# A change to a kernel

A Trainium2 kernel in raw Bass for eight cores. Each change is traced through the code before it is run; then its result is given, and at the end why.

## The inputs

From the reference program:

~~~python
kernel_name = 'mk_macaron_d1_jaxref_2048_098491'
def setup_inputs(seed: int = 0):
    np.random.seed(seed)
    _w = jnp.asarray
    def _L0_attn_setup():
        import jax, jax.numpy as jnp
        import numpy as np
        EMBED_DIM = 2048
        NUM_HEADS = 32
        HEAD_DIM = EMBED_DIM // NUM_HEADS
        BATCH = 2
        SEQ_LEN = 2048
        key = jax.random.key(seed)
        ks = jax.random.split(key, 5)
        scale = 1.0 / np.sqrt(EMBED_DIM)
        x = jax.random.normal(ks[0], (BATCH, SEQ_LEN, EMBED_DIM), dtype=jnp.float32)
        Wq = jax.random.normal(ks[1], (EMBED_DIM, EMBED_DIM), dtype=jnp.float32) * scale
        Wk = jax.random.normal(ks[2], (EMBED_DIM, EMBED_DIM), dtype=jnp.float32) * scale
        Wv = jax.random.normal(ks[3], (EMBED_DIM, EMBED_DIM), dtype=jnp.float32) * scale
        Wo = jax.random.normal(ks[4], (EMBED_DIM, EMBED_DIM), dtype=jnp.float32) * scale
        return {'x': x, 'Wq': Wq, 'Wk': Wk, 'Wv': Wv, 'Wo': Wo}
    _L0_attn_in = _L0_attn_setup()
    def _L0_ffn_setup():
        import jax, jax.numpy as jnp
        import numpy as np
        EPS = 1e-05
        NUM_BITS = 8
        def _round_ste(x):
            return x + jax.lax.stop_gradient(jnp.round(x) - x)
        def _clamp_ste(x, lo=-1.0, hi=1.0):
            return x + jax.lax.stop_gradient(jnp.clip(x, lo, hi) - x)
        def ternary_quantize(w):
            scale = jnp.maximum(jnp.mean(jnp.abs(w)), EPS)
            q = _clamp_ste(_round_ste(w / scale))
            return scale * q
        def quantized_relu2(x, num_bits=NUM_BITS, eps=EPS):
            x = jnp.square(jax.nn.relu(x))
            xmax = jnp.maximum(jnp.max(x, axis=-1, keepdims=True), eps)
            num_steps = 2 ** num_bits - 1
            return _round_ste(x / xmax * num_steps) / num_steps * xmax
        key = jax.random.key(seed)
        k1, k2, k3 = jax.random.split(key, 3)
        B, S, D = (4, 2048, 2048)
        H = 4 * D
        std = 0.5 * D ** (-0.5)
        x = jax.random.normal(k1, (B, S, D), dtype=jnp.float32)
        c_fc = jax.random.normal(k2, (D, H), dtype=jnp.float32) * std
        c_proj = jax.random.normal(k3, (D, H), dtype=jnp.float32) * std
        return {'x': x, 'c_fc': c_fc, 'c_proj': c_proj}
    _L0_ffn_in = _L0_ffn_setup()
    _d = {
        "L0_attn_x": _L0_attn_in["x"],
        "L0_attn_Wq": _L0_attn_in["Wq"],
        "L0_attn_Wk": _L0_attn_in["Wk"],
        "L0_attn_Wv": _L0_attn_in["Wv"],
        "L0_attn_Wo": _L0_attn_in["Wo"],
        "L0_ffn_c_fc": _L0_ffn_in["c_fc"],
        "L0_ffn_c_proj": _L0_ffn_in["c_proj"],
    }
    _x0 = _d["L0_attn_x"]
    _d["L0_attn_x"] = jax.random.normal(jax.random.fold_in(jax.random.key(seed), 1), (8, 2048, 2048), dtype=_x0.dtype)
    del _x0
    return _d
~~~

## The kernel

This version passes the check below. Parts that the changes do not touch are left out, as marked.

~~~python
import numpy as np
import concourse.bass as bass
import concourse.mybir as mybir
from concourse.bass_utils import run_bass_kernel_spmd
from concourse.alu_op_type import AluOpType as OP
F32 = mybir.dt.float32
BF16 = mybir.dt.bfloat16
FP16 = mybir.dt.float16
FP8 = mybir.dt.float8e4
AF = mybir.ActivationFunctionType
AX = mybir.AxisListType
S = 2048
D = 2048
H = 8192
LN_EPS = 1e-5
T_EPS = 1e-5
NELEM_W = float(D * H)
MAGIC = 12582912.0
RND = 8388608.0
# ... lines 20 to 31 stand in the diff
        self.first = tag == "A"
        def sem(name):
            return nc.alloc_semaphore(f"{tag}_{name}")
        self.v0 = 0 if self.first else 128
        self.u0 = 0 if self.first else 16
        self.h0 = 0 if self.first else 2
        if self.first:
            self.yT = [sem(f"yT{i}") for i in range(4)]
            self.ul = [sem(f"ul{i}") for i in range(2)]
            self.w1ld = [sem(f"w1ld{i}") for i in range(3)]
            self.xm_t = sem("xm_t")
            self.xm_rq = sem("xm_rq")
            self.xm_sq = sem("xm_sq")
            self.xm_d = sem("xm_d")
            self.xm_b = sem("xm_b")
            self.xm_ev = sem("xm_ev")
            self.z1 = sem("z1")
            self.z2 = sem("z2")
            self.z3 = sem("z3")
            self.ust = [sem(f"ust{i}") for i in range(3)]
            self.xl = [sem(f"xl{i}") for i in range(2)]
            self.xadd = sem("xadd")
            self.xst = [sem(f"xst{i}") for i in range(2)]
            self.mm1 = sem("mm1")
            self.relu = sem("relu")
            self.mx = sem("mx")
            self.mm2 = sem("mm2")
            self.ev2 = sem("ev2")
        else:
            self.yT, self.ul, self.w1ld = before.yT, before.ul, before.w1ld
            self.xm_t, self.xm_rq, self.xm_sq = before.xm_t, before.xm_rq, before.xm_sq
            self.xm_d, self.xm_b, self.xm_ev = before.xm_d, before.xm_b, before.xm_ev
            self.z1, self.z2, self.z3 = before.z1, before.z2, before.z3
        if self.first:
            self.wuld = [sem(f"wuld{i}") for i in range(6)]
            self.rx = [sem(f"rx{i}") for i in range(2)]
            self.vl = [sem(f"vl{i}") for i in range(3)]
        else:
            self.wuld, self.rx = before.wuld, before.rx
            self.vl = before.vl + [sem(f"vl{i}") for i in range(3, 7)]
        self.tT = sem("tT")
        self.wpe = sem("wpe")
        self.wsb = sem("wsb")
        self.wad = sem("wad")
        self.wrl = sem("wrl")
        self.wmx = sem("wmx")
        self.wust = [sem(f"wust{i}") for i in range(4)]
        self.sS = sem("sS")
        self.swd = sem("swd")
        self.swp = sem("swp")
        if not self.first:
            self.swst = [sem(f"swst{i}") for i in range(3)]
        self.vpe = sem("vpe")
        self.vsb = sem("vsb")
        self.vev = sem("vev")
        self.rst = [sem(f"rst{i}") for i in range(2)]
    def pairs1(self):
        return 16 if self.first else 32
    def blocks(self):
        return (2, 3) if self.first else (0, 1, 2, 3)
    def item0(self):
        return 64 if self.first else 0
    def bank1(self, role, n, xy):
        return 2 * ((role + (3 if self.first else 0) - n) % 4) + xy
    def bank2(self, role, m, xy):
        return 2 * ((role - m) % 4) + xy
    def w1slot(self, i):
        return (1, 0, 2)[i % 3] if self.first else i % 3
    def w1raw(self, i):
        return self.first or i < 16
    def w1count(self, i):
        before = 0 if self.first else (160, 192, 160)[self.w1slot(i)]
        return before + sum(32 if self.w1raw(k) else 16
                            for k in range(i + 1) if self.w1slot(k) == self.w1slot(i))
    def wulot(self, wi):
        return wi if wi < 2 else 2 + (wi - 2) % 4
    def wucount(self, wi):
        before = 0 if self.first else (16, 16, 224, 224, 208, 208)[self.wulot(wi)]
# ... lines 110 to 112 left out
        before = 0 if self.first or w % k > 2 else (608, 592, 592)[w % k]
# ... lines 114 to 128 left out
        return (0,) * 7
    return (2, 1, 1, 1, 2, 1, 1) if m % 2 == 0 else (2, 2, 2, 1, 0, 0, 0)
def yn_count(t):
    return t + 3 if t < 8 else (1, 2, 1, 2, 11, 12, 3, 4)[t - 8]
def g_tiles():
    items = []
    for cg in range(4):
        for i in range(4 * cg + 4):
            c0 = max(i * 128, cg * 512)
            items.append(("main", cg, i, c0, (cg + 1) * 512 - c0, "D" if i >= 4 * cg else "A"))
        done = [cg - 1] if cg else []
        for g in done + ([3] if cg == 3 else []):
            for j in range(4 * g, 4 * g + 4):
                for b in range(0, j, 4):
                    w = min(4, j - b)
                    eng = "A" if len(items) % 2 else "D"
                    items.append(("mirror", g, j, b * 128, w * 128, eng))
    return items
def build_program():
    nc = bass.Bass("TRN2", target_bir_lowering=False)
    x_h = nc.dram_tensor("x", [S, D], F32, kind="ExternalInput").ap()
    cfc_h = nc.dram_tensor("cfc", [16, 128, 8192], F32, kind="ExternalInput").ap()
    cpj_h = nc.dram_tensor("cpj", [16, 128, 8192], F32, kind="ExternalInput").ap()
    watt_h = nc.dram_tensor("watt", [16, 128, 8192], F32, kind="ExternalInput").ap()
    id_h = nc.dram_tensor("identin", [128, 128], F32, kind="ExternalInput").ap()
    out_h = nc.dram_tensor("out", [S, D], F32, kind="ExternalOutput").ap()
    w1d = nc.dram_tensor("w1d", [16, 128, 16384], FP8).ap()
    w2d = nc.dram_tensor("w2d", [28, 128, 8192], FP8).ap()
    u_d = nc.dram_tensor("u_d", [64, 128, 1024], FP16).ap()
    uw_d = nc.dram_tensor("uw_d", [4, 32, 128, 1024], FP16).ap()
    x1d = nc.dram_tensor("x1d", [S, D], F32).ap()
    x2d = nc.dram_tensor("x2d", [S, D], F32).ap()
    yd = nc.dram_tensor("yd", [S, D], FP16).ap()
    base = 17408
    def at(name, shape, dtype, off):
        return nc.alloc_sbuf_tensor_at(name, shape, dtype, offset=base + off)
    identf = at("identf", [128, 128], F32, 0)
    offm = at("offm", [128, 128], F32, 512)
    onesf = at("onesf", [128, 128], F32, 1024)
    identh = at("identh", [128, 128], FP16, 1536)
    vec = at("vec", [128, 256], F32, 1792)
    pmat = at("pmat", [128, 64], F32, 2816)
    bst = at("bst", [128, 8 * 24], F32, 3072)
    O_MB = 4 * KB
    O_Y0 = 12 * KB
    O_Y1 = 44 * KB
    O_ACC = 76 * KB
    O_W = 140 * KB
    O_Q = 172 * KB
    O_US = 188 * KB
    O_UL = 194 * KB
    O_Z = 198 * KB
    V_SB, V_INV, V_EPSQ, V_C, V_NMAGIC, V_PMAGIC = 0, 2, 4, 5, 6, 7
    V_MX, V_M2, V_RQ, V_SQ, V_T, V_SC = 16, 32, 48, 64, 80, 96
    V_MV, V_VAR, V_STD, V_RS, V_NB, V_TT = 112, 128, 136, 144, 152, 160
    V_DG, V_NM, V_SUM, V_RSUM, V_PART = 168, 184, 200, 216, 232
    LATE = 92
    def col(c, n=1):
        return vec[:, c:c + n]
    mb = [at(f"mb{h}", [128, 1024], F32, O_MB + h * 4 * KB) for h in range(2)]
    yTA = [at(f"yTA{h}", [128, 16 * 1024], FP16, o) for h, o in enumerate((O_Y0, O_Y1))]
    aP = [at(f"aP{h}", [128, 16 * 1024], FP16, o) for h, o in enumerate((O_Y0, O_Y1))]
    acc = at("acc", [128, 8 * 2048], F32, O_ACC)
    xs = [at(f"xs{i}", [128, 2048], F32, O_ACC + i * 8 * KB) for i in range(4)]
    ys = [at(f"ys{i}", [128, 2048], FP16, O_ACC + (32 + 4 * i) * KB) for i in range(4)]
    wp = [at(f"wp{i}", [128, 2048], F32, O_W + i * 8 * KB) for i in range(4)]
    qs = [at(f"qs{i}", [128, 8192], FP8, O_Q + i * 8 * KB) for i in range(2)]
    us = [at(f"us{i}", [128, 1024], FP16, o)
          for i, o in enumerate((O_US, O_US + 2 * KB, O_US + 4 * KB, O_Q + 14 * KB))]
    ul = [at(f"ul{i}", [128, 1024], FP16, O_UL + i * 2 * KB) for i in range(2)]
    zz = [at(f"zz{i}", [128, 1024], F32, O_Z + i * 4 * KB) for i in range(2)]
    tT = [at(f"tT{i}", [128, 8 * 512], FP16, O_ACC + i * 8 * KB) for i in range(3)]
    w1 = [at(f"w1{i}", [128, 14336], FP8, o)
          for i, o in enumerate((O_Q, O_ACC + 24 * KB, O_ACC + 38 * KB))]
    keep = [at(f"keep{i}", [128, 2048], F32, O_Y1 + i * 8 * KB) for i in range(4)]
    junk = [at(f"junk{i}", [128, 2048], BF16, O_ACC + (56 + 4 * i) * KB) for i in range(2)]
# ... lines 205 to 210 stand in the diff
    t3x = at("t3x", [128, 4096], FP8, O_W + 16 * KB)
    sS = [at(f"sS{i}", [128, 16 * 256], FP16, o)
          for i, o in enumerate((O_W, O_Q, O_W + 16 * KB))]
    wu = [at(f"wu{i}", [128, 8192], FP8, o)
          for i, o in enumerate((O_W + 8 * KB, O_W + 24 * KB, O_ACC, O_ACC + 8 * KB,
                                 O_ACC + 16 * KB, O_ACC + 24 * KB))]
    acw = at("acw", [128, 4 * 2048], F32, O_ACC + 32 * KB)
    xr = [at(f"xr{i}", [128, 2048], F32, o) for i, o in enumerate((O_MB, O_Z))]
    vl = [at(f"vl{i}", [128, 1024], FP16, o)
          for i, o in enumerate((O_UL, O_UL + 2 * KB, O_US + 4 * KB, O_W + 8 * KB, O_W + 10 * KB,
                                 O_W + 12 * KB, O_W + 14 * KB))]
    yna = at("yna", [128, 8 * 2048], FP16, O_Y0)
# ... lines 223 to 229 stand in the diff
    def ynat(t):
        return yna[:, t * 2048:(t + 1) * 2048] if t < 8 else ynb[t - 8][:]
    G16 = at("G16", [128, 16 * 2048], FP16, O_ACC)
    Pm = [at(f"Pm{i}", [128, 8 * 2048], BF16, o) for i, o in enumerate((O_W, O_Y0))]
    wsm = at("wsm", [128, 16 * 2048], BF16, O_ACC)
    Mm = [at(f"Mm{i}", [128, 8 * 2048], BF16, o) for i, o in enumerate((O_W, O_Y0))]
    Nm = at("Nm", [128, 16 * 2048], BF16, O_ACC)
    wb = [at(f"wb{i}", [128, 8192], BF16, O_Y1 + i * 16 * KB) for i in range(2)]
    wst = [at(f"wst{i}", [128, 2048], F32, O_Q + i * 8 * KB) for i in range(2)]
    xt = [at(f"xt{i}", [128, 2048], F32, O_W + i * 8 * KB) for i in range(3)]
    y2 = [at(f"y2{i}", [128, 2048], FP16, O_W + (24 + 4 * i) * KB) for i in range(2)]
    yTt = [at(f"yTt{i}", [128, 2048], FP16, o)
           for i, o in enumerate((O_Z, O_Z + 4 * KB, O_US, O_US + 4 * KB))]
    ps = nc.alloc_psum_tensor("ps", [128, 4096], F32)
    def bank(b, n=512):
        return ps[:, b * 512:b * 512 + n]
    A = Ffn(nc, "A")
    Cc = Ffn(nc, "C", A)
# ... lines 248 to 254 stand in the diff
    s_qst = [sem(f"qst{i}") for i in range(2)]
    s_sign2 = sem("sign2")
    s_tq = sem("tq")
    s_t3 = sem("t3")
    s_q2st = [sem(f"q2st{i}") for i in range(3)]
    s_tst = [sem(f"tst{i}") for i in range(TQ)]
    s_xr = [sem(f"xr{i}") for i in range(2)]
    s_xs = [sem(f"xs{i}") for i in range(4)]
    s_lv = sem("lv")
    s_ls = sem("ls")
    s_lc = sem("lc")
    s_ynorm = sem("ynorm")
    s_turn = sem("turn")
    s_part = sem("part")
    s_tot = sem("tot")
    s_scale = sem("scale")
    s_yn = sem("yn")
    s_yv = sem("yv")
    s_yd = [sem(f"yd{i}") for i in range(2)]
    g_pe = sem("g_pe")
    g_evA = sem("g_evA")
    g_evD = sem("g_evD")
    s_wst = [sem(f"wst{i}") for i in range(2)]
    s_cva = sem("cva")
    s_wo = sem("wo")
    s_wv = sem("wv")
    p_pe = sem("p_pe")
    p_ev = sem("p_ev")
    sc_pe = sem("sc_pe")
    sc_mx = sem("sc_mx")
    sc_exp = sem("sc_exp")
    sc_rs = sem("sc_rs")
    m_pe = sem("m_pe")
    m_ev = sem("m_ev")
    n_pe = sem("n_pe")
    n_ev = sem("n_ev")
    s_yTt = [sem(f"yTt{i}") for i in range(4)]
    s_xt = [sem(f"xt{i}") for i in range(3)]
    s_x2 = [sem(f"x2{i}") for i in range(3)]
    o_pe = sem("o_pe")
    o_ev = sem("o_ev")
    s_y2 = sem("y2")
    GT = g_tiles()
    g_val = []
    counts = {"A": 0, "D": 0}
    g_after = {}
    for it in GT:
        counts[it[5]] += 1
        g_val.append(counts[it[5]])
        if it[0] == "main":
            g_after[it[1]] = dict(counts)
    g_total = dict(counts)
    def pe_mm1_slab(te, s):
        if s == 0:
            for i in range(4):
                te.wait_ge(A.yT[i], 32)
        for jl in range(4):
            for tb in range(2):
                n = s * 8 + jl * 2 + tb
                if n >= NBANK:
                    te.wait_ge(A.mx, n - NBANK + 1)
                for dc in range(16):
                    if jl % 2 == 0 and tb == 0 and dc % 8 == 0:
                        te.wait_ge(s_sign, 4 * s + jl + dc // 8 + 1)
                    o = ((1, 2), (0, 3))[jl // 2][dc // 8] * 2048 + (dc % 8) * 256 + (jl % 2) * 128
                    i = te.matmul(bank(n % NBANK), qs[s % 2][:, o:o + 128],
                                  yTA[0][:, dc * 1024 + tb * 512:dc * 1024 + (tb + 1) * 512],
                                  start=(dc == 0), stop=(dc == 15))
                i.then_inc(A.mm1, 1)
    def pe_w1_pair(te, F, h, i, n, mid):
        slab = w1[F.w1slot(i)]
        y = yTA[h]
        d0 = [y[:, c * 1024:(c + 1) * 1024] for c in range(16)]
        def moving(op, c):
            if op == 0:
                return d0[c][:, 0:512]
# ... lines 331 to 412 left out
    def pe_mm2_slab(te, kp, dp):
        i2 = kp * 4 + dp
        te.wait_ge(s_sign2, 8 * (i2 + 1))
        for tc in range(8):
# ... lines 417 to 419 left out
            elif n2 < 4:
                te.wait_ge(A.wad, 92)
            elif n2 < NBANK:
# ... lines 423 to 433 left out
    def pe_w2_pair(te, F, m, mid):
# ... lines 435 to 447 left out
        for k, (op, role, fresh) in enumerate(SLOTS):
            wi = m * 7 + k
            for xy in range(2):
                if xy == 0:
                    te.wait_ge(F.wuld[F.wulot(wi)], F.wucount(wi))
                if k == 0 and xy == 0:
# ... lines 454 to 457 left out
                    elif not F.first:
                        te.wait_ge(F.wad, 6 * (last - 1 + m) + 6)
                    elif m == 1:
                        te.wait_ge(A.ev2, 128)
                if k == 1:
                    if m >= 1:
                        te.wait_ge(F.vev, 14 * (m - 1) + 7 + xy)
                    elif not F.first:
# ... lines 466 to 474 left out
                if k == 3:
                    if m >= 1:
                        te.wait_ge(F.vev, 14 * (m - 1) + 13 + xy)
                    elif not F.first:
# ... lines 479 to 603 left out
                    te.wait_ge(p_ev, n - 7)
                for k in range(16):
                    i = te.matmul(bank(n % 8), G16[:, k * 2048 + dc * 128:k * 2048 + (dc + 1) * 128],
                                  wb[fq % 2][:, k * 512:(k + 1) * 512],
                                  start=(k == 0), stop=(k == 15))
                i.then_inc(p_pe, 1)
    def pe_scores(te):
        te.wait_ge(p_ev, 64)
        for ec in range(16):
            if ec % 4 == 0:
                te.wait_ge(s_cva, 16 + 4 * (ec // 4 + 1))
            if ec >= 2:
                te.wait_ge(sc_exp, ec - 1)
            wq = wb[(ec // 4) % 2]
            for ft in range(4):
                for dc in range(16):
                    i = te.matmul(bank((ec % 2) * 4 + ft),
                                  wq[:, dc * 512 + (ec % 4) * 128:dc * 512 + (ec % 4 + 1) * 128],
                                  Pm[dc // 8][:, (dc % 8) * 2048 + ft * 512:
                                              (dc % 8) * 2048 + (ft + 1) * 512],
                                  start=(dc == 0), stop=(dc == 15))
            i.then_inc(sc_pe, 1)
    def pe_m(te):
        te.wait_ge(sc_exp, 15)
        for gq in range(4):
            for fc in range(16):
                n = gq * 16 + fc
                if n == 4:
                    te.wait_ge(sc_exp, 16)
                if n >= 8:
                    te.wait_ge(m_ev, n - 7)
                for ec in range(16):
                    if fc == 0:
                        te.wait_ge(s_wo, gq * 16 + ec + 1)
                    if n == 0 and ec == 15:
                        te.wait_ge(sc_exp, 16)
                    i = te.matmul(bank(n % 8), wsm[:, ec * 2048 + fc * 128:ec * 2048 + (fc + 1) * 128],
                                  wb[gq % 2][:, ec * 512:(ec + 1) * 512],
                                  start=(ec == 0), stop=(ec == 15))
                i.then_inc(m_pe, 1)
    def pe_n(te):
        te.wait_ge(m_ev, 64)
        for dq in range(4):
            te.wait_ge(s_wv, 4 * (dq + 1))
            for dl in range(4):
                for gq in range(4):
                    n = (dq * 4 + dl) * 4 + gq
                    if n >= 8:
                        te.wait_ge(n_ev, n - 7)
                    for fc in range(16):
                        i = te.matmul(bank(n % 8),
                                      wb[dq % 2][:, fc * 512 + dl * 128:fc * 512 + (dl + 1) * 128],
                                      Mm[fc // 8][:, (fc % 8) * 2048 + gq * 512:
                                                  (fc % 8) * 2048 + (gq + 1) * 512],
                                      start=(fc == 0), stop=(fc == 15))
                    i.then_inc(n_pe, 1)
    def pe_o(te):
        te.wait_ge(n_ev, 64)
        for t in range(16):
            te.wait_ge(s_yTt[t % 4], 16 * (t // 4 + 1))
            for gq in range(4):
                n = t * 4 + gq
                if n >= 8:
                    te.wait_ge(o_ev, n - 7)
                for dc in range(16):
                    i = te.matmul(bank(n % 8), yTt[t % 4][:, dc * 128:(dc + 1) * 128],
                                  Nm[:, dc * 2048 + gq * 512:dc * 2048 + (gq + 1) * 512],
                                  start=(dc == 0), stop=(dc == 15))
                i.then_inc(o_pe, 1)
    def tensor_program(te):
        pe_ffn(te, A)
        pe_gram(te)
        pe_p(te)
        pe_scores(te)
        pe_m(te)
        pe_n(te)
# ... lines 680 to 689 stand in the diff
                se.wait_ge(s_wfree, k - 1)
        se.activation(out=out[:], in_=piece(k)[:], func=AF.Abs, bias=0.0, scale=1.0,
                      accum_out=pmat[:, p:p + 1]).then_inc(s_wfree, 1)
    def act_sign(se, k, u):
        s = u // 4
        done = 4 * s + ORD.index(u % 4) + 1
        se.wait_ge(s_r, done)
        if u % 4 == ORD[0] and s >= 2:
            se.wait_ge(A.mm1, 8 * (s - 1))
            se.wait_ge(s_qst[s % 2], 16 * (s // 2))
        i = se.activation(out=qs[s % 2][:, (u % 4) * 2048:(u % 4 + 1) * 2048], in_=piece(k)[:],
                          func=AF.Sign, bias=col(V_NMAGIC), scale=1.0, saturate=False)
        i.then_inc(s_sign, 1)
# ... lines 703 to 709 stand in the diff
                      bias=col(V_PMAGIC), scale=col(V_INV + 1)).then_inc(s_r, 1)
    def act_sign2(se, k):
        i2 = k // 8
        se.wait_ge(s_r, 64 + k + 1)
        if k % 8 == 0:
            if i2 == 0:
                se.wait_ge(A.wpe, 14 * 14)
            if i2 == 2:
                se.wait_ge(s_wfree, 192)
            if i2 >= 3:
                se.wait_ge(A.mm2, 8 * (i2 - 2))
                se.wait_ge(s_tq, 3 * ((i2 - 3) // 2 + 1))
                se.wait_ge(s_t3, (i2 - 3) // 2 + 1)
                se.wait_ge(s_q2st[i2 % 3], q2count(i2 - 3))
        if i2 == 1 and k % 8 == 6:
            se.wait_ge(A.wust[3], 16 * 16)
        se.activation(out=qs2[i2 % 3][:, (k % 8) * 1024:(k % 8 + 1) * 1024], in_=wp2[k % 4][:],
                      func=AF.Sign, bias=col(V_NMAGIC), scale=1.0,
                      saturate=False).then_inc(s_sign2, 1)
    def q2count(i2):
        return 16 * sum(2 - i % 2 for i in range(i2 % 3, i2 + 1, 3))
    def act_relu(se, n):
        w = n // 2
        if n % 2 == 0 and w >= 3:
            se.wait_ge(A.ust[w % 3], 16 * (w // 3))
        se.wait_ge(A.mm1, n + 1)
        se.activation(out=us[w % 3][:, (n % 2) * 512:(n % 2 + 1) * 512], in_=bank(n % NBANK),
                      func=AF.Relu, bias=0.0, scale=1.0).then_inc(A.relu, 1)
    def act_w1_copy(se, F, n, q):
        k = (0, 1, 2)[q // 2]
        xy = q % 2
        se.wait_ge(F.wpe, 14 * n + 2 * k + xy + 1)
        if n >= 1:
            se.wait_ge(F.wmx, 8 * (n - 1) + q + 1)
            se.wait_ge(F.wrl, 8 * (n - 1) + q + 1)
        elif not F.first and q == 0:
            se.wait_ge(o_pe, 64)
        role = (RA, RC, RA)[k]
        se.activation(out=sb1[q][:], in_=bank(F.bank1(role, n, xy)), func=AF.Copy, bias=0.0,
                      scale=1.0).then_inc(F.wsb, 1)
    def act_w1_relu(se, F, n, q):
        k, xy = q // 2, q % 2
        jl = xy + (0, 2, 0, 2)[k]
        half = (0, 1, 1, 0)[k]
        if k in (0, 1):
            if n >= 1:
                se.wait_ge(F.wust[jl], 16 * n)
            elif F.first and jl < 3:
                se.wait_ge(A.ust[jl], 16 * (22, 21, 21)[jl])
            elif F.first:
                se.wait_ge(s_qst[1], 128)
        if k < 3:
            se.wait_ge(F.wad, 6 * n + q + 1)
            src = sb1[(0, 1, 2, 3, 4, 5)[q]][:]
        else:
            se.wait_ge(F.wpe, 14 * n + 13 + xy)
            src = bank(F.bank1(RA, n, xy))
        se.activation(out=us[jl][:, half * 512:(half + 1) * 512], in_=src, func=AF.Relu,
                      bias=0.0, scale=1.0).then_inc(F.wrl, 1)
    def act_w2_copy(se, F, m, q):
        k = q // 2
        xy = q % 2
        se.wait_ge(F.vpe, 14 * m + 2 * k + xy + 1)
        if m >= 1:
            se.wait_ge(F.vev, 14 * (m - 1) + q + 1)
        elif q == 0:
            if F.first:
                se.wait_ge(s_q2st[1], q2count(13))
                se.wait_ge(s_tq, 21)
                se.wait_ge(s_t3, 7)
                for i in (0, 1, 3):
                    se.wait_ge(F.wust[i], 16 * 16)
            else:
                for i in range(4):
                    se.wait_ge(F.wust[i], 16 * 32)
        role = (RA, RC, RA)[k]
        se.activation(out=sb2[q][:], in_=bank(F.bank2(role, m, xy)), func=AF.Copy, bias=0.0,
                      scale=1.0).then_inc(F.vsb, 1)
    def act_square(se, F, v):
        se.wait_ge(F.z1, F.v0 + v + 1)
        se.activation(out=zz[v % 2][:], in_=zz[v % 2][:], func=AF.Square, bias=0.0,
                      scale=1.0).then_inc(F.z2, 1)
    def act_xmax_sqrt(se, F, h):
        se.wait_ge(F.xm_rq, F.h0 + h + 1)
        se.activation(out=col(V_SQ + h * 8, 8), in_=col(V_RQ + h * 8, 8), func=AF.Sqrt,
                      bias=0.0, scale=1.0).then_inc(F.xm_sq, 1)
# ... lines 796 to 798 left out
        se.activation(out=mb[h][:], in_=ps[:, lo * 512:lo * 512 + 1024], func=AF.Copy, bias=0.0,
                      scale=1.0).then_inc(F.xm_ev, 1)
# ... lines 801 to 803 left out
        se.activation(out=col(V_STD + half * 4, 4), in_=col(V_VAR + half * 4, 4), func=AF.Sqrt,
                      bias=0.0, scale=1.0).then_inc(s_ls, 1)
# ... lines 806 to 821 left out
        se.dma_start(out=xr[t % 2][:], in_=x1d[t * 128:(t + 1) * 128, :]).then_inc(s_xr[t % 2], 16)
# ... lines 823 to 827 left out
        se.activation(out=ynat(t), in_=xr[t % 2][:], func=AF.Identity, bias=col(V_NB + t),
                      scale=col(V_RS + t)).then_inc(s_yn, 1)
# ... lines 830 to 845 left out
    def act_ffn(se, F):
# ... lines 847 to 917 left out
        early = 0
        for m in range(pairs):
# ... lines 920 to 922 left out
            def squares(q):
                nonlocal v, late, early
# ... lines 925 to 935 left out
                if first and m >= 6 and q >= 3:
                    act_norm1_early(se, early)
                    if early < 6:
                        act_xr(se, early + 2)
                    early += 1
# ... lines 941 to 1005 left out
        act_ffn(se, Cc)
    def dve_rstd(ve, c, n, o):
        std, var = col(V_STD + c, n), col(V_VAR + c, n)
        rs, tt = col(V_RS + o, n), col(V_TT + c, n)
        ve.reciprocal(out=rs, in_=std)
        ve.drain()
        ve.tensor_mul(out=tt, in0=rs, in1=rs)
        ve.drain()
        ve.tensor_mul(out=tt, in0=tt, in1=var)
        ve.drain()
        ve.tensor_scalar(out=tt, in0=tt, scalar1=-0.5, scalar2=1.5, op0=OP.mult, op1=OP.add)
        ve.drain()
        ve.tensor_mul(out=rs, in0=rs, in1=tt)
        ve.drain()
        mean = vec[:, V_MV + 2 * c:V_MV + 2 * (c + n)].rearrange("p (n k) -> p n k", k=2)[:, :, 0]
        return ve.scalar_tensor_tensor(out=col(V_NB + o, n), in0=mean, scalar=-1.0, in1=rs,
                                       op0=OP.mult, op1=OP.mult)
    def dve_aggr(ve, c, b):
        ve.bn_aggr(out=vec[:, V_MV + 2 * c:V_MV + 2 * c + 2], in_=bst[:, b * 24:(b + 1) * 24])
    def dve_var(ve, c, n):
        var = vec[:, V_MV + 2 * c:V_MV + 2 * (c + n)].rearrange("p (n k) -> p n k", k=2)[:, :, 1]
        return ve.tensor_scalar(out=col(V_VAR + c, n), in0=var, scalar1=LN_EPS, scalar2=None,
                                op0=OP.add)
    def dve_ln0_stats(ve, j):
        for t in (2 * j, 2 * j + 1):
            ve.wait_ge(s_xs[t % 4], 16 * (t // 4 + 1))
            for c in range(4):
                ve.bn_stats(out=bst[:, (t % 2) * 24 + c * 6:(t % 2) * 24 + c * 6 + 6],
                            in_=xs[t % 4][:, c * 512:(c + 1) * 512])
        ve.drain()
        dve_aggr(ve, 0, 0)
        dve_aggr(ve, 1, 1)
        ve.drain()
        dve_var(ve, 0, 2).then_inc(s_lv, 1)
    def dve_ln0_norm(ve, j):
        ve.wait_ge(s_ls, j + 1)
        dve_rstd(ve, 0, 2, 0)
        ve.drain()
        for t in (2 * j, 2 * j + 1):
            if t >= 4:
                ve.wait_ge(A.yT[t % 4], 16 * (t // 4))
            ve.tensor_scalar(out=ys[t % 4][:], in0=xs[t % 4][:], scalar1=col(V_RS + t % 2),
                             scalar2=col(V_NB + t % 2), op0=OP.mult,
                             op1=OP.add).then_inc(s_ynorm, 1)
    def dve_turn0(ve, t):
        ve.wait_ge(s_turn, t + 1)
        dst = yTA[0][:].rearrange("p (k c) -> p k c", c=1024)
        for b in range(4):
            ve.tensor_copy(out=dst[:, 4 * b:4 * b + 4, t * 128:(t + 1) * 128],
                           in_=bank((t % 2) * 4 + b).rearrange("p (k c) -> p k c", c=128)
                           ).then_inc(A.yT[t % 4], 4)
    def dve_mean(ve, wi):
        ve.wait_ge(s_wfree, 64 if wi == 0 else 192)
        ve.tensor_reduce(out=col(V_PART + wi), in_=pmat[:], axis=AX.X, op=OP.add).then_inc(s_part, 1)
    def dve_scale(ve, wi):
        ve.wait_ge(s_tot, wi + 1)
        sb = col(V_SB + wi)
        ve.tensor_scalar(out=sb, in0=mean_at(wi), scalar1=1.0 / NELEM_W,
                         scalar2=T_EPS, op0=OP.mult, op1=OP.max)
        ve.drain()
        ve.reciprocal(out=col(V_INV + wi), in_=sb)
        ve.drain()
        if wi == 0:
            ve.tensor_mul(out=col(V_C), in0=sb, in1=sb)
            ve.drain()
            ve.reciprocal(out=col(V_EPSQ), in_=col(V_C))
            ve.drain()
            i = ve.tensor_scalar(out=col(V_EPSQ), in0=col(V_EPSQ), scalar1=T_EPS, scalar2=None,
                                 op0=OP.mult)
        else:
            ve.tensor_mul(out=col(V_C), in0=col(V_C), in1=sb)
            ve.drain()
            i = ve.tensor_scalar(out=col(V_C), in0=col(V_C), scalar1=0.5 / 255.0, scalar2=None,
                                 op0=OP.mult)
        i.then_inc(s_scale, 1)
        ve.drain()
    def dve_round_w(ve, k, u):
# ... lines 1083 to 1089 stand in the diff
        ve.wait_ge(A.relu, n + 1)
        m = mb[0][:, (n % 2) * 512:(n % 2 + 1) * 512]
        if n < 2:
            i = ve.tensor_scalar(out=m, in0=bank(n % NBANK), scalar1=0.0, scalar2=None, op0=OP.max)
        else:
            ve.wait_ge(A.mx, n - 1)
            i = ve.tensor_tensor(out=m, in0=bank(n % NBANK), in1=m, op=OP.max)
        i.then_inc(A.mx, 1)
    def mean_at(wi):
        b = 6 if wi == 0 else A.bank1(RD, 13, 0)
        return ps[:, b * 512:b * 512 + 1]
    def scan_bank(F, h):
        if F.first:
            return F.bank1(RD, 1, 0) if h == 0 else 0
        return F.bank1(RD, 17, 0) if h == 0 else F.bank2(RD, 1, 0)
    def spread_bank(F, h):
        if F.first:
            return F.bank1(RD, 4, 0) if h == 0 else 0
        return F.bank1(RD, 20, 0) if h == 0 else F.bank2(RD, 3, 0)
    def dve_w1_add(ve, F, n, q):
        k, xy = q // 2, q % 2
        slot = (6, 8, 10)[k] + xy
        role = (RB, RA, RC)[k]
        ve.wait_ge(F.wpe, 14 * n + slot + 1)
        own = (0, 2, 4)[k] + xy
        ve.wait_ge(F.wsb, 6 * n + own + 1)
        ve.tensor_tensor(out=sb1[own][:], in0=bank(F.bank1(role, n, xy)), in1=sb1[own][:],
                         op=OP.add).then_inc(F.wad, 1)
    def dve_w1_max(ve, F, n, q):
        h = 1 if F.first else n // 16
        k, xy = q // 2, q % 2
        half = (0, 1, 1, 0)[k]
        m = mb[h][:, half * 512:(half + 1) * 512]
        if k < 3:
            ve.wait_ge(F.wad, 6 * n + q + 1)
            src = sb1[q][:]
        else:
            ve.wait_ge(F.wrl, 8 * n + q + 1)
            src = bank(F.bank1(RA, n, xy))
        if n % 16 == 0 and q in (0, 2):
            i = ve.tensor_scalar(out=m, in0=src, scalar1=0.0, scalar2=None, op0=OP.max)
        else:
            ve.wait_ge(F.wmx, 8 * n + q)
            i = ve.tensor_tensor(out=m, in0=src, in1=m, op=OP.max)
        i.then_inc(F.wmx, 1)
    def dve_w1_t(ve, F, h, q):
        yv = yTA[h][:].rearrange("p (k c) -> p k c", c=1024)
        b11, b12 = yv[:, 0:8, 0:512], yv[:, 0:8, 512:1024]
        b21, b22 = yv[:, 8:16, 0:512], yv[:, 8:16, 512:1024]
        t0 = 0 if F.first else 4 * h
        tv = [t[:].rearrange("p (k c) -> p k c", c=512) for t in tT]
        if q == 0:
            out, x, y = tv[0], b12, b11
        if q == 1:
            ve.wait_ge(F.tT, t0 + 1)
            out, x, y = tv[1], b22, tv[0]
        if q == 2:
            out, x, y = tv[2], b22, b12
        if q == 3:
            ve.wait_ge(F.tT, t0 + 3)
            out, x, y = b12, b21, tv[1]
        if not F.first and h == 1 and q < 3:
            ve.wait_ge(F.wpe, 14 * 15 + (4, 6, 10)[q])
        ve.tensor_tensor(out=out, in0=x, in1=y, op=OP.subtract).then_inc(F.tT, 1)
    def dve_w1_pair(ve, F, n, fill):
        fill(0)
        for k in range(3):
            for xy in range(2):
                dve_w1_add(ve, F, n, 2 * k + xy)
            for xy in range(2):
                dve_w1_max(ve, F, n, 2 * k + xy)
            fill(k + 1)
        for xy in range(2):
            dve_w1_max(ve, F, n, 6 + xy)
    def dve_w1_s(ve, F, i):
        slab = w1[F.w1slot(i)]
        a11, a12, a22, s1, s2, s3, a21 = [slab[:, b * 2048:(b + 1) * 2048] for b in range(7)]
        ve.wait_ge(F.w1ld[F.w1slot(i)], F.w1count(i))
        ve.tensor_tensor(out=s1, in0=a21, in1=a22, op=OP.add, saturate=False).then_inc(F.swd, 1)
        ve.wait_ge(F.swd, 2 * i + 1)
        ve.tensor_tensor(out=s2, in0=s1, in1=a11, op=OP.subtract,
                         saturate=False).then_inc(F.swd, 1)
        ve.tensor_tensor(out=s3, in0=a11, in1=a21, op=OP.subtract,
                         saturate=False).then_inc(F.swp, 1)
        ve.wait_ge(F.swd, 2 * i + 2)
        ve.wait_ge(F.swp, 2 * i + 1)
        ve.tensor_tensor(out=a21, in0=a12, in1=s2, op=OP.subtract,
                         saturate=False).then_inc(F.swp, 1)
    def dve_tq(ve, pr, q):
# ... lines 1179 to 1203 left out
        if pr == 0 and q < 2:
            ve.wait_ge(s_wfree, 192)
        elif q == 1:
            ve.wait_ge(s_tst[1], 32 * pr)
        ve.tensor_tensor(out=tq[q % 2][:], in0=x, in1=y, op=OP.subtract,
                         saturate=False).then_inc(s_tq, 1)
# ... lines 1210 to 1213 left out
        ve.tensor_reduce(out=mx, in_=ps[:, lo * 512:lo * 512 + 1024].rearrange("p (t k) -> p t k", k=128),
                         axis=AX.X, op=OP.max)
        ve.drain()
        ve.tensor_mul(out=m2, in0=mx, in1=mx)
        ve.drain()
        ve.tensor_scalar(out=m2, in0=m2, scalar1=col(V_EPSQ), scalar2=None, op0=OP.max)
        ve.drain()
        ve.reciprocal(out=rq, in_=m2)
        ve.drain()
        ve.tensor_scalar(out=rq, in0=rq, scalar1=255.0, scalar2=None,
                         op0=OP.mult).then_inc(F.xm_rq, 1)
# ... lines 1225 to 1227 left out
        ve.reciprocal(out=tt, in_=sq)
        ve.drain()
        ve.tensor_mul(out=tt, in0=tt, in1=rq)
        ve.drain()
        ve.tensor_add(out=tt, in0=tt, in1=sq)
        ve.drain()
        ve.tensor_scalar(out=tt, in0=tt, scalar1=0.5, scalar2=None, op0=OP.mult)
# ... lines 1235 to 1240 left out
        ve.tensor_scalar(out=col(V_SC + h * 8, 8), in0=col(V_M2 + h * 8, 8), scalar1=col(V_C),
                         scalar2=None, op0=OP.mult)
# ... lines 1243 to 1261 left out
        ve.tensor_tensor(out=zz[v % 2][:].rearrange("p (k c) -> p k c", c=512),
                         in0=ld[:].rearrange("p (k c) -> p k c", c=512), in1=m,
                         op=OP.mult).then_inc(F.z1, 1)
    def dve_round_a(ve, F, v):
        g, jl = v // 16, v % 16
        ve.wait_ge(F.z2, F.v0 + v + 1)
        if F.first:
            if jl == 0:
                if g == 0:
                    ve.wait_ge(F.mm1, 128)
                elif g == 1:
                    ve.wait_ge(F.wpe, 14 * 16)
                elif g < 6:
# ... lines 1275 to 1277 left out
        elif jl == 0:
# ... lines 1279 to 1282 left out
        ve.tensor_scalar(out=aP[g % 2][:, jl * 1024:(jl + 1) * 1024], in0=zz[v % 2][:],
                         scalar1=RND, scalar2=RND, op0=OP.add,
                         op1=OP.subtract).then_inc(F.z3, 1)
# ... lines 1286 to 1316 left out
        ve.tensor_tensor(out=out, in0=x, in1=y, op=op).then_inc(F.sS, 1)
# ... lines 1318 to 1330 left out
        ve.scalar_tensor_tensor(out=a, in0=bank(PLAIN2[n2 % NBANK]), scalar=col(V_SC + tc),
                                in1=a, op0=OP.mult, op1=OP.add).then_inc(A.ev2, 1)
# ... lines 1333 to 1340 left out
        ve.tensor_tensor(out=a, in0=a, in1=xq[b % 2][:], op=OP.add).then_inc(A.xadd, 1)
    def dve_w2_ev(ve, F, m, e):
# ... lines 1343 to 1357 left out
        else:
# ... lines 1359 to 1361 left out
            elif kg == 1:
                ve.wait_ge(F.vev, 14 * (m - 2) + e + 1)
            src = bank(F.bank2((RB, RA, RC, RA)[e // 2 - 3], m, xy))
        ve.scalar_tensor_tensor(out=a, in0=src, scalar=sc, in1=a, op0=OP.mult,
                                op1=OP.add).then_inc(F.vev, 1)
# ... lines 1367 to 1643 left out
        ve.tensor_copy(out=identh[:], in_=identf[:])
        ve.tensor_scalar(out=offm[:], in0=identf[:], scalar1=-1.0, scalar2=1.0, op0=OP.mult,
                         op1=OP.add)
# ... lines 1647 to 1664 left out
        to = w2d[(kp // 2 * 2 + np_) * 7:(kp // 2 * 2 + np_) * 7 + 7]
# ... lines 1666 to 1675 left out
            gp.wait_ge(s_tq, 3 * pr + 2)
            gp.dma_start(out=to[2][:, c:c + 4096], in_=tq[1][:]).then_inc(s_tst[1], 16)
            gp.wait_ge(s_tq, 3 * pr + 3)
            gp.dma_start(out=to[6][:, c:c + 4096], in_=tq[0][:]).then_inc(s_tst[0], 16)
            gp.wait_ge(s_t3, pr + 1)
            if pr < 7:
                gp.dma_start(out=to[4][:, c:c + 4096], in_=tq[1][:]).then_inc(s_tst[1], 16)
            else:
                gp.dma_start(out=to[4][:, c:c + 4096], in_=t3x[:]).then_inc(s_tst[0], 16)
    def pool_w1_s(gp, F, i):
        slab = w1[F.w1slot(i)]
        if not F.first:
            gp.wait_ge(F.swp, 2 * i + 2)
            gp.dma_start(out=w1d[i][:, 8192:16384],
                         in_=slab[:, 6144:14336]).then_inc(F.swst[i % 3], 16)
    def pool_x1(gp, dp, g):
        gp.wait_ge(A.ev2, 96 + 8 * dp + 4 * g + 4)
        rows = x1d[g * 512:(g + 1) * 512, dp * 512:(dp + 1) * 512]
        src = acc[:].rearrange("p (t c) -> p t c", c=2048)[:, 4 * g:4 * g + 4, dp * 512:(dp + 1) * 512]
        gp.dma_start(out=rows.rearrange("(t p) c -> p t c", p=128), in_=src).then_inc(A.xst[g], 16)
    def pool_y(gp, t):
        gp.wait_ge(s_yv if t in (10, 11, 14, 15) else s_yn, yn_count(t))
        gp.dma_start(out=yd[t * 128:(t + 1) * 128, :], in_=ynat(t)).then_inc(s_yd[t % 2], 16)
    def pool_ffn(gp, F, dst):
        n = 0
        if F.first:
            for s in range(16):
                gp.wait_ge(s_sign, 4 * (s + 1))
                gp.dma_start(out=w1d[s][:, 0:8192], in_=qs[s % 2][:]).then_inc(s_qst[s % 2], 16)
                if s == 15:
                    pool_w1_s(gp, F, 0)
                for jl in range(4):
                    pool_u(gp, s * 4 + jl)
        for n in range(F.pairs1()):
            if n < 15:
                pool_w1_s(gp, F, n + 1)
            for jl in range(4):
                pool_uw(gp, F, n, jl)
        if F.first:
            for i2 in range(16):
                pool_q2(gp, i2)
                if i2 >= 12:
                    for g in range(2):
                        pool_x1(gp, i2 - 12, g)
        for m in range(4 * len(F.blocks())):
            if (m // 2) % 2 == 0:
                continue
            tb = F.blocks()[m // 4]
            np_ = m % 2
            if F.first and m >= 6:
                for t in range(4 * (m - 6), 4 * (m - 5)):
                    pool_y(gp, t)
            for tile in range(4):
                gp.wait_ge(F.vev, 14 * m + 11 + tile)
                t = tb * 4 + tile
                gp.dma_start(out=dst[t * 128:(t + 1) * 128, np_ * 1024:(np_ + 1) * 1024],
                             in_=acw[:, tile * 2048 + np_ * 1024:tile * 2048 + (np_ + 1) * 1024]
                             ).then_inc(F.rst[np_], 16)
            if F.first and np_:
                for tile in range(4):
                    pool_y(gp, tb * 4 + tile)
    def pool_program(gp):
        pool_ffn(gp, A, x1d)
        for t in range(16):
            if t == 15:
                pool_w1_s(gp, Cc, 0)
            gp.wait_ge(o_ev, 4 * (t + 1))
            gp.dma_start(out=x2d[t * 128:(t + 1) * 128, :],
                         in_=xt[t % 3][:]).then_inc(s_x2[t % 3], 16)
        pool_ffn(gp, Cc, out_h)
    def piece_src(k):
        src = cfc_h if k < 128 else cpj_h
        k %= 128
        sl = 15 - k // 4 if k < 64 else (k - 64) // 4
        return src[sl, :, (k % 4) * 2048:(k % 4 + 1) * 2048]
    def sp_piece(sy, k):
# ... lines 1752 to 1760 stand in the diff
        if t == 8:
            sy.wait_ge(s_wfree, 64)
        sy.dma_start(out=xs[t % 4][:], in_=x_h[t * 128:(t + 1) * 128, :]).then_inc(s_xs[t % 4], 16)
    def sp_turn(sy, F, src, t):
        dst = yTA[t // 8][:].rearrange("p (k c) -> p k c", c=1024)[:, :, (t % 8) * 128:(t % 8 + 1) * 128]
        sy.dma_start(out=dst, in_=src[:], transpose=True).then_inc(F.yT[t % 4], 16)
    def sp_turn0(sy, t):
        sy.wait_ge(s_ynorm, t + 1)
        if t == 8:
            sy.wait_ge(s_sign, 8)
        sp_turn(sy, A, ys[t % 4], t)
    def sp_piece2(sy, k):
        if k >= 4:
            sy.wait_ge(s_sign2, k - 3)
        else:
            sy.wait_ge(s_wfree, 192)
        sy.dma_start(out=wp2[k % 4][:],
                     in_=cpj_h[k // 8, :, (k % 8) * 1024:(k % 8 + 1) * 1024]
                     ).then_inc(s_wld[k % 4], 16)
    def sp_w1(sy, F, i):
        slot = F.w1slot(i)
        if F.first:
            if i == 0:
                sy.wait_ge(s_ynorm, 16)
            if i == 2:
                for q in range(4):
                    sy.wait_ge(F.yT[q], 64)
            if i == 1:
                sy.wait_ge(A.mm1, 128)
                for q in range(2):
                    sy.wait_ge(s_qst[q], 128)
            sy.wait_ge(s_qst[i % 2], 16 * (i // 2 + 1))
        elif i == 0:
            sy.wait_ge(s_wv, 16)
        elif i < 3:
            sy.wait_ge(o_pe, 64)
        if i >= 3:
            sy.wait_ge(F.wpe, 14 * (i - 2))
            if not F.first and i - 3 < 16:
                sy.wait_ge(F.swst[i % 3], 16 * ((i - 3) // 3 + 1))
        if F.w1raw(i):
            sy.dma_start(out=w1[slot][:, 12288:14336],
                         in_=w1d[i][:, 0:2048]).then_inc(F.w1ld[slot], 16)
            sy.dma_start(out=w1[slot][:, 0:6144],
                         in_=w1d[i][:, 2048:8192]).then_inc(F.w1ld[slot], 16)
            return
        sy.wait_ge(F.swst[(i - 16) % 3], 16 * ((i - 16) // 3 + 1))
        sy.dma_start(out=w1[slot][:],
                     in_=w1d[i - 16][:, 2048:16384]).then_inc(F.w1ld[slot], 16)
    def sp_u(sy, F, v):
        k = 2 if v < NUL else len(F.vl)
        w = v - NUL
        if v < NUL:
            if v >= 2:
                sy.wait_ge(F.z1, F.v0 + v - 1)
        elif w >= k:
            sy.wait_ge(F.z1, F.v0 + v - k + 1)
        elif w < 2:
            sy.wait_ge(F.z1, F.v0 + NUL - 1 + w)
        elif w == 2:
            sy.wait_ge(F.wust[2], 16 * F.pairs1())
        else:
            sy.wait_ge(F.vpe, 2)
        if v < F.item0():
            sy.wait_ge(F.ust[v % 3], 16 * (v // 3 + 1))
            src = u_d[v]
        else:
            j = v - F.item0()
            tb, kg, q = F.blocks()[j // 32], (j // 16) % 2, 2 * (j % 16)
            jc = (2 * kg + (q % 16) // 8) * 16 + (8 if q >= 16 else 0) + q % 8
            n = jc // 4 + (16 if tb >= 2 and not F.first else 0)
            for i in (jc % 4, jc % 4 + 1):
                sy.wait_ge(F.wust[i], 16 * (n + 1))
            src = uw_d[tb, jc // 2]
        if v < NUL:
            sy.dma_start(out=ul[v % 2][:], in_=src).then_inc(F.ul[v % 2], 16)
        else:
            sy.dma_start(out=vl[w % k][:], in_=src).then_inc(F.vl[w % k], 16)
    def sp_wu(sy, F, wi):
# ... lines 1840 to 1849 left out
        elif wi == 1:
# ... lines 1851 to 1853 left out
        elif wi < 6:
# ... lines 1855 to 1868 left out
        sy.dma_start(out=wu[slot][:], in_=w2d[(kg * 2 + np_) * 7 + op]).then_inc(F.wuld[slot], 16)
# ... lines 1870 to 1883 left out
        sy.dma_start(out=dst, in_=rows.rearrange("(t p) c -> p t c", p=128)).then_inc(F.rx[np_], 16)
# ... lines 1885 to 1890 left out
        sy.dma_start(out=xq[b % 2][:],
                     in_=x_h[tc * 128:(tc + 1) * 128, dp * 512:(dp + 1) * 512]
                     ).then_inc(A.xl[b % 2], 16)
# ... lines 1894 to 1978 left out
    def sp_wst(sy, r):
# ... lines 1980 to 1982 left out
        elif r - 2 < 32:
            sy.wait_ge(s_cva, r - 1)
        elif r - 2 < 48:
# ... lines 1986 to 1988 left out
        sy.dma_start(out=wst[r % 2][:],
                     in_=watt_h[n, :, (r % 4) * 2048:(r % 4 + 1) * 2048]).then_inc(s_wst[r % 2], 16)
# ... lines 1991 to 1997 left out
        sy.dma_start(out=dst, in_=yd[t * 128:(t + 1) * 128, :],
                     transpose=True).then_inc(s_yTt[t % 4], 16)
# ... lines 2000 to 2005 left out
        sy.dma_start(out=xt[t % 3][:], in_=x1d[t * 128:(t + 1) * 128, :]).then_inc(s_xt[t % 3], 16)
# ... lines 2007 to 2028 left out
        sy.dma_start(out=identf[:], in_=id_h).then_inc(s_const, 16)
# ... lines 2030 to 2063 left out
~~~

## The check

Each version is built for the chip and then run in the instruction-level simulator with its race detector on. The run must end, and the outputs must be finite and agree with the reference within bounds. A version can fail by a data race, a semaphore race, a deadlock, NaN or inf, wrong values, a read of memory that it has not written, or a refusal by the build. The simulator fills memory that was never written with NaN and refuses most reads of bytes that still belong to an earlier tile.

## Change 1, to the kernel above

~~~diff
--- before.py
+++ after.py
@@ -20,12 +20,16 @@
 KB = 1024
 NBANK = 6
 TQ = 2
+RING_LESS = (64, 64, 80, 80)
 def piece_val(k):
+    if k < 56:
+        return 16 * (k // 6 + 1)
+    early = RING_LESS[k % 4]
     if k < 64:
-        return 16 * (k // 4 + 1)
+        return 16 * (k // 4 + 1) - early
     if k < 68:
-        return 16 * 16
-    return 16 * (k // 4 - 1)
+        return 16 * 16 - early
+    return 16 * (k // 4 - 1) - early
 class Ffn:
     def __init__(self, nc, tag, before=None):
         self.tag = tag
@@ -205,6 +209,7 @@
     sb1 = [at(f"sb1{i}", [128, 512], F32, O_ACC + (52 + 2 * i) * KB) for i in range(6)]
     sb2 = [at(f"sb2{i}", [128, 512], F32, O_Q + (8 + 2 * i) * KB) for i in range(6)]
     qs2 = qs + [at("qs2", [128, 8192], FP8, O_W)]
+    wx = [at(f"wx{i}", [128, 2048], F32, O_Q + i * 8 * KB) for i in range(2)]
     wp2 = [at(f"wp2{i}", [128, 1024], F32, o) for i, o in
            enumerate((O_W + 8 * KB, O_W + 12 * KB, O_W + 16 * KB, O_W + 28 * KB))]
     tq = [at(f"tq{i}", [128, 4096], FP8, O_W + (20 + 4 * i) * KB) for i in range(TQ)]
@@ -223,7 +228,11 @@
     ynb = [at(f"ynb{i}", [128, 2048], FP16, O_W + o * KB)
            for i, o in enumerate((8, 12, 24, 28, 0, 4, 16, 20))]
     xq = [at(f"xq{i}", [128, 512], F32, O_US + 2 * i * KB) for i in range(2)]
+    def wld(k):
+        return s_wld[k % 6 if k < 56 else k % 4]
     def piece(k):
+        if k < 56:
+            return (wp + wx)[k % 6]
         if 56 <= k < 60:
             return keep[k - 56]
         return keep[k - 68] if 68 <= k < 72 else wp[k % 4]
@@ -248,7 +257,7 @@
     sem = nc.alloc_semaphore
     s_const = sem("const")
     s_cst2 = sem("cst2")
-    s_wld = [sem(f"wld{i}") for i in range(4)]
+    s_wld = [sem(f"wld{i}") for i in range(6)]
     s_wfree = sem("wfree")
     s_r = sem("r")
     s_sign = sem("sign")
@@ -680,10 +689,10 @@
         pe_o(te)
         pe_ffn(te, Cc)
     def act_mean(se, k, wi, p):
-        se.wait_ge(s_wld[k % 4], piece_val(k))
+        se.wait_ge(wld(k), piece_val(k))
         if wi == 1 and p == 0:
             se.wait_ge(s_part, 1)
-        out = wp[k % 4]
+        out = piece(k)
         if 56 <= k < 64:
             out = junk[k % 2]
             if k >= 58:
@@ -703,7 +712,7 @@
         se.wait_ge(s_sign, done)
         se.nop().then_inc(s_wfree, 1)
     def act_round2(se, k):
-        se.wait_ge(s_wld[k % 4], 736 + 16 * (k // 4 + 1))
+        se.wait_ge(s_wld[k % 4], 736 - RING_LESS[k % 4] + 16 * (k // 4 + 1))
         if k == 0:
             se.wait_ge(s_scale, 2)
         se.activation(out=wp2[k % 4][:], in_=wp2[k % 4][:], func=AF.Identity,
@@ -1083,7 +1092,7 @@
         if k < 68:
             ve.wait_ge(s_wfree, k - 3)
         if k < 68 or k >= 72:
-            ve.wait_ge(s_wld[k % 4], piece_val(k))
+            ve.wait_ge(wld(k), piece_val(k))
         ve.tensor_scalar(out=piece(k)[:], in0=piece(k)[:], scalar1=col(V_INV + u // 64),
                          scalar2=MAGIC, op0=OP.mult, op1=OP.add).then_inc(s_r, 1)
     def dve_max(ve, n):
@@ -1752,9 +1761,11 @@
         if 72 <= k < 132:
             back = 8 if k < 76 else 4
             sy.wait_ge(s_wfree, 4 * ((k - back) // 4) + ORD.index(k % 4) + 1)
-        elif k >= 4:
+        elif k >= 56:
             sy.wait_ge(s_wfree, k - 3)
-        sy.dma_start(out=piece(k)[:], in_=piece_src(k)).then_inc(s_wld[k % 4], 16)
+        elif k >= 6:
+            sy.wait_ge(s_wfree, k - 5)
+        sy.dma_start(out=piece(k)[:], in_=piece_src(k)).then_inc(wld(k), 16)
     def sp_x0(sy, t):
         if t >= 4:
             sy.wait_ge(s_ynorm, t - 3)
~~~

### Trace

1. The hunks in order.
 - `piece_val`: pieces below 56 count `16 * (k // 6 + 1)`; later ones subtract `RING_LESS = (64, 64, 80, 80)`.
 - `wx`: two 8 KiB F32 tiles at `O_Q` and `O_Q + 8 KB`, the bytes of `qs[0]` and `qs[1]`.
 - `wld(k)` and `piece(k)`: below 56, semaphore `s_wld[k % 6]` and buffer `(wp + wx)[k % 6]`.
 - `s_wld` grows from 4 to 6 semaphores.
 - `act_mean`: waits on `wld(k)` and writes `piece(k)` in place.
 - `act_round2`: its base 736 loses `RING_LESS[k % 4]`.
 - `dve_round_w`: waits on `wld(k)`.
 - `sp_piece`: `s_wfree >= k - 5` for 6 to 55, `k - 3` from 56 outside 72 to 131; it increments `wld(k)`.

2. Counts. Do the constants agree? 56 = 9·6 + 2, so slots 0 and 1 carry 10 loads (160) and slots 2 to 5 carry 9 (144). The old ring of four gave each slot 14 loads, 224. The differences are 64, 64, 80, 80, equal to `RING_LESS`. Piece 56: 16·15 − 64 = 176 = 160 + 16. Piece 58: 240 − 80 = 160 = 144 + 16. Piece 60: 256 − 64 = 192. Pieces 64 to 67 reuse the data of 60 to 63 (`piece_src` gives slab 0 for both) and wait for 256 − early, the same 192 or 176. Piece 72: 16·17 − 64 = 208, the next load on slot 0. `act_round2`: 48 groups of four less the two groups not reloaded is 46 loads, 736, less early. The totals close.

3. Buffers in the ring. Piece 6 goes to `wp[0]` after `s_wfree >= 1`, which `act_mean(0)` raises when its in-place write completes. Piece 30 goes to `wp[0]` after `s_wfree >= 25`, meaning piece 24 is consumed. Piece 55 goes to `wp[1]` after 50, meaning piece 49 is consumed. Pieces 0 to 5 meet untouched bytes. The ring is safe up to 55.

4. Buffers at the change of ring. The last ring users are 54 in `wp[0]`, 55 in `wp[1]`, 50 in `wp[2]`, 51 in `wp[3]`, 52 in `wx[0]` and 53 in `wx[1]`. Piece 60 overwrites `wp[0]` after `s_wfree >= 57`, above the 55 it needs. Piece 61 overwrites `wp[1]` after 58, above 56. Pieces 62 and 63 wait for 59 and 60. Pieces 56 to 59 go to `keep`, a different area. No data overlap arises from the buffers themselves.

5. `wx` against `qs`. The first writer of `qs[0]` is `act_sign`, which waits on `s_r`. `dve_round_w` raises it from pieces scaled by `V_INV`, which follows `s_part` and `s_wfree >= 64`. By then pieces 52 and 53 are read and rewritten. `us[3]`, `w1[0]`, `sb2`, `sS[1]` and `wst` share this area and belong to later phases; `w1slot(0)` of A is slot 1 at `O_ACC + 24 KB`, so the early load does not touch it. The overlay closes with `ve.wait_ge(s_wfree, 64 if wi == 0 else 192)`.

6. `act_mean` output. For k from 56 to 63 it is replaced by `junk`. For the cpj means, k from 128, `piece(k)` is `wp[k % 4]`, as the old line wrote. The operand is F32 SBUF on ScalarE with input equal to output, a legal form. No difference remains.

7. Semaphores at the change of ring. Which loads share a semaphore while both may be in flight? Inside the ring, load k increments `s_wld[k % 6]` after `s_wfree >= k - 5`, so `act_mean(k - 6)` has already passed its wait on that semaphore. For piece 56, `wld(56)` is `s_wld[0]`, because 56 % 4 = 0. The preceding load on `s_wld[0]` is piece 54, because 54 % 6 = 0, and its wait is for `piece_val(54)` = 160.

8. The gate of piece 56 is `elif k >= 56: sy.wait_ge(s_wfree, k - 3)`, that is 53. `s_wfree` is 53 once `act_mean(52)` has finished. Piece 54 is consumed only at 55. Thus SP can issue piece 56 while `s_wld[0]` is at 144 with piece 54 still moving. Both add to the same semaphore, and `act_mean(54)` waits for 160. Some of the 16 increments can come from piece 56 before all of piece 54 has landed.

9. Does queue order close this? Both loads are issued from SP. The Trainium skill's DMA page says completion is not FIFO per issuing engine, and that two DMAs in flight on one semaphore can let the earlier wait pass on the later DMA's engine increments, leaving stale partitions. SP order therefore does not close it.

10. Piece 57 repeats it: `wld(57)` is `s_wld[1]`, gated by `s_wfree >= 54`, while piece 55 (55 % 6 = 1, wait for 160) is consumed only at 56. Piece 58 uses `s_wld[2]`, last used by 50 and consumed at 51, with gate 55: safe. Piece 59 uses `s_wld[3]`, last used by 51, consumed at 52, with gate 56: safe. Piece 60 on `s_wld[0]` follows 56, consumed at 57, with gate 57: safe. Before the change, 56 followed 52 on slot 0, and gate 53 was exact; the six-slot ring moved the predecessor to 54 and the gate did not follow.

11. Could another SP wait between pieces 54 and 56 cover it? The SP program's order is left out. Of the printed helpers, `sp_x0` waits for 64 only at t = 8; t from 4 to 7 wait on `s_ynorm`, and no printed line ties those to piece 54. The printed gate alone does not order it.

12. The remaining pieces from 72 have their old waits on `s_wld[k % 4]`, and `s_wld[4]` and `s_wld[5]` end at 144 unused. No wait lacks its total, so no deadlock follows from a missing count.

13. Weighing: counts, buffers and overlays close. The one fault is the wait of `act_mean(54)` on `s_wld[0]` for 160, which piece 56's increments can also meet, with its twin at 55 and 57. A stale read would be a consequence on some schedules; the missing order holds by the printed lines on all of them. The forecast is a semaphore race at the hand-over from six slots to four; an unseen SP wait is the main chance of a pass.

Verdict before the run: it fails with a semaphore race (chance of passing: 17 in 100).

### Result

The version failed with a semaphore race.

~~~text
SemaphoreRace: Activation (I-31162) waits for semaphore $187 wld0 >= 160, which can be met by SP (I-37163) (incremented it to 160) and also by SP (I-37167) (incremented it to 176): on hardware the wait may pass after either.
~~~

## Trying a fix

Steps 8 and 10 found it: `wld0 >= 160` is the wait of `act_mean(54)`, piece 54 raises it to 160 and piece 56 to 176, with the twin at 55 and 57. Running the `k % 6` semaphores through piece 59 makes both printed gates exact without delaying a load.

~~~diff
--- before.py
+++ after.py
@@ -21,7 +21,7 @@
 NBANK = 6
 TQ = 2
-RING_LESS = (64, 64, 80, 80)
+RING_LESS = (80, 80, 80, 80)
 def piece_val(k):
-    if k < 56:
+    if k < 60:
         return 16 * (k // 6 + 1)
     early = RING_LESS[k % 4]
@@ -230,5 +230,5 @@
     xq = [at(f"xq{i}", [128, 512], F32, O_US + 2 * i * KB) for i in range(2)]
     def wld(k):
-        return s_wld[k % 6 if k < 56 else k % 4]
+        return s_wld[k % 6 if k < 60 else k % 4]
     def piece(k):
         if k < 56:
~~~

Pieces 56 to 59 now follow 50 to 53 on their semaphores, consumed at counts 51 to 54, under gates 53 to 56. Pieces 60 to 63 follow 54 to 57 under gates 57 to 60, where 55 to 58 are needed. Every slot carries ten loads before 60, so each deduction is 80: piece 60 waits for 176 and piece 72 for 192. Buffers and gates stay unchanged. A hidden conflict around `wx` remains the risk, but it seems small. Chance of passing: 88 in 100.

The patched version passed the check.

The run confirms that the patched version passes; it was not run on a chip. The patch cures the fault and gives up nothing of the change: the six buffers and the gates stay. "makes both printed gates exact" is false: pieces 56 and 57 need 51 and 52 and are gated at 53 and 54, two more than needed. Another place to mend is the gate in `sp_piece`, at 55 and 56 for these pieces.

## Why change 1 failed

The message reports a break of this rule: where two DMAs each add 16 to one semaphore, the later one's increment must be ordered after the `>=` wait for the earlier count, or after the increments which that wait counts. The Trainium skill's DMA page says the same of two DMAs in flight on one semaphore: the wait can pass with partitions still stale. Before the change, the ring of four used the same four-step distance for its semaphores as for its gate, so `k - 3` covered the preceding load. After it, piece 56 follows piece 54 on `s_wld[0]` under a gate of 53, where the wait for piece 54 is passed for certain only at 55. On a chip `act_mean(54)` could therefore sum stale data; not run.

The trace in hindsight. The forecast was right. Steps 7 and 8 decided it, and step 10 gave the twin. Recounted: 10 and 9 loads per slot, the gates of pieces 57 to 60, and the old base of 46 loads, 736.

Step 11 rested on the left-out SP order; the result settles that no unseen wait orders the increments of piece 56 after the wait for piece 54 or after the landing of piece 54. The message does not name the twin at piece 57; by the code the patched version lacks it, as 57 moves to slot 3 and follows 51.

To carry over. When a ring of DMA slots changes its depth partway, check at the hand-over that each load is issued after the wait for the previous load on the same semaphore, or after that load's full increment, separately from the previous user of the same buffer.
